# A change to a kernel

A Trainium2 kernel in raw Bass. Each change is traced through the code before it is run; then its result is given, and at the end why.

## The inputs

From the reference program:

~~~python
kernel_name = 'mk_metaformer_d4_conv_nhwc256_r4_afb31f'
~~~

The reference program's inputs, by name, type and shape:

~~~text
x: float32 [16, 16, 16, 64]
L0_conv_w1: float32 [64]
L0_conv_b1: float32 [1]
L0_conv_w2: float32 [64]
L0_conv_b2: float32 [1]
L0_conv_w3: float32 [64]
L0_conv_b3: float32 [1]
L0_ffn_attention_mask: float32 [8, 1, 1, 1024]
L0_ffn_wr: float32 [64, 1]
L0_ffn_br: float32 [1]
L0_ffn_w1: float32 [64, 256]
L0_ffn_b1: float32 [256]
L0_ffn_w2: float32 [256, 64]
L0_ffn_b2: float32 [64]
L1_conv_om_kernel: float32 [3, 3, 64, 27]
L1_conv_om_bias: float32 [27]
L1_conv_kernel: float32 [576, 64]
L1_conv_bias: float32 [64]
L1_ffn_gate_w: float32 [64, 8]
L1_ffn_gate_b: float32 [8]
L1_ffn_W1: float32 [8, 64, 128]
L1_ffn_b1: float32 [8, 128]
L1_ffn_W2: float32 [8, 128, 64]
L1_ffn_b2: float32 [8, 64]
L2_conv_W: float32 [64, 64]
L2_ffn_router_w: float32 [8, 64]
L2_ffn_w1: float32 [8, 64, 64]
L2_ffn_b1: float32 [8, 64]
L2_ffn_w2: float32 [8, 64, 64]
L2_ffn_b2: float32 [8, 64]
L3_conv_w: float32 [64, 64, 3, 3]
L3_conv_b: float32 [64]
L3_conv_u1: complex64 [64, 1, 1, 1]
L3_conv_u2: complex64 [1, 64, 1, 1]
L3_conv_u3: complex64 [1, 1, 3, 1]
L3_ffn_Wr: float32 [64, 8]
L3_ffn_br: float32 [8]
L3_ffn_ln_g: float32 [8, 64]
L3_ffn_ln_b: float32 [8, 64]
L3_ffn_W1: float32 [8, 64, 256]
L3_ffn_b1: float32 [8, 256]
L3_ffn_W2: float32 [8, 256, 64]
L3_ffn_b2: float32 [8, 64]
~~~

## The kernel

This version passes the check below. Parts that the changes do not touch are left out, as marked.

~~~python
from contextlib import ExitStack
import concourse.bass as bass
from concourse import mybir
F32 = mybir.dt.float32
F32R = mybir.dt.float32r
BF16 = mybir.dt.bfloat16
I32 = mybir.dt.int32
ALU = mybir.AluOpType
ACT = mybir.ActivationFunctionType
AX = mybir.AxisListType
P = 128
C = 64
IMG = 16
NT = 4
BLK = NT * P
PIX = IMG * IMG
E = 8
NB = 8
TAPS = 9
KEEP = PIX // 2 - 1
PARTS = 3
HALF = IMG // 2
QUAD = 32
EPS_C, EPS_T = 1e-6, 1e-5
EPS_OF = [EPS_C, EPS_T, EPS_C, EPS_T, EPS_C, EPS_T, EPS_C, EPS_T]
PADDED = (2, 6)
SPLIT0 = {0: 0, 1: 8, 2: 16, 3: 24, 5: 32, 6: 40, 7: 48}
MOE = {3: 8, 5: 4, 7: 16}
CHUNK0 = {1: 0, 3: 16, 5: 80, 7: 112}
MOE0 = {3: 0, 5: 8, 7: 16}
PAIRS = E // 2
# ... lines 32 to 34 left out
SPLITS = {2: 2, 3: 16, 7: 20}
CREDIT = 2
PAIR_CREDIT = 4
def units_of(s):
    if s == 5:
        return [(c,) for c in range(MOE[s])]
    return [(c, c + 1) for c in range(0, MOE[s], 2)]
def weight_of(s, c):
    if s != 7:
        return c
    j, r = c // 4, c % 4
    return 2 * (2 * j + r % 2) + r // 2
def pair_of(s, c):
    return {3: c // 2, 5: c, 7: c // 4}[s]
def metaformer(nc, a, out):
    ctx = ExitStack()
    with ctx:
        def sb(name, shape, dt=F32):
            return ctx.enter_context(nc.sbuf_tensor(name, shape, dt))
        def sem(name):
            return ctx.enter_context(nc.semaphore(name))
        banks = ctx.enter_context(nc.psum_tensor("banks", [P, 8, 512], F32))
        bank = [banks[:, i, :] for i in range(8)]
        X = sb("X", [P, NB * NT, C])
        V = [sb(f"V{u}", [P, NT, C]) for u in range(2)]
        XN = sb("XN", [P, NT, C])
        VT = [sb(f"VT{u}", [C, BLK]) for u in range(2)]
        VS = [sb(f"VS{u}", [P, BLK], F32R) for u in range(2)]
# ... lines 63 to 72 left out
        VP = [sb(f"VP{u}", [P, 2, IMG + 2, IMG + 2], F32R) for u in range(2)]
# ... lines 74 to 85 left out
        before = sb("before", [P, 2, PIX])
# ... lines 87 to 125 left out
        XV = sb("XV", [P, NT, C])
        tmp = sb("tmp", [P, NT, C])
        cwide_rows = sb("cwide", [P, PAIRS * BLK])
        OMK = view(cwide_rows, 1536, (TAPS, 3 * TAPS))
# ... lines 130 to 134 left out
        KC = sb("KC", [P, TAPS, C])
# ... lines 136 to 142 left out
        HB = [sb(f"HB{u}", [P, NT * TAPS, P], BF16) for u in range(2)]
        HT = sb("HT", [P, 2, 2, BLK], BF16)
        XR = sb("XR", [P, 3, BLK])
        S = view(scratch, 0, (3, 2, BLK))
        Z = [view(region, u * NT * TAPS * C, (NT, TAPS * C)) for u in range(2)]
# ... lines 148 to 179 left out
        VM = [sb(f"VM{u}", [P, PIX]) for u in range(2)]
# ... lines 181 to 199 left out
        U = sb("U", [C, 3, TAPS + 1])
# ... lines 201 to 244 left out
        omt_psum = sem("omt_psum")
        omt_ready = sem("omt_ready")
        yt_ready = sem("yt_ready")
        y_turned = sem("y_turned")
# ... lines 249 to 284 left out
        ht_psum = sem("ht_psum")
        ht_ready = sem("ht_ready")
        xr_psum = sem("xr_psum")
        xr_ready = sem("xr_ready")
# ... lines 289 to 305 left out
        def row(ap):
            return ap.rearrange("(o n) -> o n", o=1)
        def col(ap):
            return ap.rearrange("(n o) -> n o", o=1)
        def bcast(ap, n):
            return row(ap).to_broadcast([n, ap.shape[0]])
# ... lines 312 to 357 left out
        def trips(eng, s, body):
            with eng.Fori(0, NB // 2 - 1) as i:
                body(i, s, s, 0)
            body(NB // 2 - 1, s, s + 1, NB)
        ctx.enter_context(nc.allow_non_contiguous_dma(reason="small vectors onto partitions"))
        block = ctx.enter_context(nc.Block())
        def pair(p):
            return banks[:, 2 + 2 * p:4 + 2 * p, :]
        def turned_hats(j):
            return bank[7][:, j * BLK // 2:(j + 1) * BLK // 2].bitcast(BF16)
        def inside(u, j, h):
            return VP[u][j * C:(j + 1) * C, :, 1 + h * IMG // 2:1 + (h + 1) * IMG // 2, 1:IMG + 1]
# ... lines 370 to 390 left out
            def link(ins):
                steps[0] += 1
                ins.then_inc(pool_step, 1)
                pool.wait_ge(pool_step, steps[0])
# ... lines 395 to 431 left out
            def add(out, x, y):
                link(pool.tensor_tensor(out, x, y, ALU.add))
            def sub(out, x, y):
                link(pool.tensor_tensor(out, x, y, ALU.subtract))
            def mul(out, x, y):
                link(pool.tensor_tensor(out, x, y, ALU.mult))
            def sum3(out, v):
                part = [v[:, :, j] if len(v.shape) == 3 else v[:, :, :, j] for j in range(3)]
                add(out, part[0], part[1])
                add(out, out, part[2])
            def over(v, n, axis):
                w = v.rearrange("p (o h w) -> p o h w", o=1, h=1) if axis == 0 else v.rearrange("p (o h w) -> p o h w", o=1, w=1)
                return w.to_broadcast([P, n, 3, 3])
            mhw = Mm[:].rearrange("p r (h w) -> p r h w", h=3)
            cp4 = cp[:].rearrange("p a r (h w) -> p a r h w", h=3)
            def products(v, axis):
                for r2 in range(2):
                    ins = pool.tensor_tensor(cp4[:, :, r2], mhw, over(v[:, r2], 2, axis), ALU.mult)
                link(ins)
            def d_step():
                products(vc, 1)
                sub(cs[:, 0], cp[:, 1, 0], cp[:, 0, 1])
                add(cs[:, 1], cp[:, 0, 0], cp[:, 1, 1])
                sum3(dc[:, 0], cs[:].rearrange("p r (h w) -> p r w h", h=3))
# ... lines 456 to 475 left out
            def times_q(t):
                for r2 in range(2):
                    ins = pool.tensor_tensor(cp[0:C, r2], t[:, r2:r2 + 1, 0:TAPS].to_broadcast([C, 2, TAPS]), qv[0:C], ALU.mult)
                link(ins)
            def sum9(out):
                v = cs[0:C].rearrange("p r (h w) -> p r h w", h=3)
                add(cs3[0:C], v[:, :, :, 0], v[:, :, :, 1])
                add(cs3[0:C], cs3[0:C], v[:, :, :, 2])
                add(out[:], cs3[0:C, :, 0], cs3[0:C, :, 1])
                add(out[:], out[:], cs3[0:C, :, 2])
            def squares(count):
                mul(sqv[:, 0:count], dc[:, 0:count], dc[:, 0:count])
                add(sq3[:, 0:count], sqv[:, 0:count, 0], sqv[:, 0:count, 1])
                sum3(nsq[:, 0:count], sq3[:, 0:count])
# ... lines 490 to 516 left out
            def rewind():
                pool.sem_clear(pool_step)
                steps[0] = 0
            def sigma_start():
                pool.wait_ge(sigma_loaded, 16 * len(sigma_loads))
                link(pool.tensor_scalar(vb[:, 1:2], vb[:, 1:2], -1.0, None, ALU.mult))
                link(pool.tensor_copy(vc[:], ubc[:].rearrange("p h r -> p r h")))
                pool.nop().then_inc(ch_req, 1)
            def sigma_matrix():
                pool.wait_ge(ch_act, 2)
                link(pool.tensor_copy(Mm[:].rearrange("p r k -> p (r k)"), msum[:, 0:2 * TAPS]))
                rewind()
            def sigma():
                d_step()
                squares(1)
                link(pool.tensor_tensor(nrm[:, 0:1], nsq[:, 0:1], half[:, 0:1], ALU.pow))
                link(pool.tensor_scalar(scl[:, 0:1], nrm[:, 0:1], 1e-12, None, ALU.add))
                link(pool.tensor_tensor(scl[:, 1:2], nsq[:, 0:1], minus1[:, 0:1], ALU.pow))
                pool.tensor_tensor(invsig[:], scl[:, 0:1], scl[:, 1:2], ALU.mult).then_inc(sig_ready, 1)
            def prep(b, s):
                if s == 8:
                    return
                pool.wait_ge(var_ready, b + (NB * s + 1))
                pool.tensor_tensor(rstd[:], vareps[:], neghalf[:], ALU.pow).then_inc(rstd_ready, 1)
            def prep_token(b, s):
                if s == 7:
                    pool.wait_ge(var2_ready, b + 1)
                    pool.tensor_tensor(rstd[:], vareps[:], neghalf[:], ALU.pow).then_inc(rstd2_ready, 1)
            def powers(m, s):
                pool.wait_ge(lg_ready, m + 1)
                if s == 3:
                    pool.tensor_tensor(ex[:].rearrange("p t e -> p (t e)"), euler[:],
                                       lg[:].rearrange("p t e -> p (t e)"), ALU.pow).then_inc(ex_ready, 1)
                else:
                    pool.tensor_tensor(ex2[:], euler[:, 0:NT], m2[:], ALU.pow).then_inc(ex_ready, 1)
# ... lines 552 to 585 left out
            def split(hi, raw, lo, first=None):
                link(pool.tensor_copy(hi, raw))
                pool.tensor_tensor(lo, raw, (first or hi).bitcast(F32), ALU.subtract).then_inc(split_ready, 1)
# ... lines 589 to 612 left out
                    powers(MOE0[s], s)
                prep(1, s)
                prep_token(1, s)
                if s == 0:
                    front()
                    rewind()
                if s == 1:
                    pool.wait_ge(w_loaded, 16 * len(loads))
                    split(KC_hi[:], KC[:].rearrange("p k f -> p (k f)"), KC_lo[:])
                    split(OMK_cols[:, :, 0, 0:3 * TAPS], OMK, OMK_cols[:, :, 1, 0:3 * TAPS])
                    rewind()
                if s == 6:
                    sigma()
                    rewind()
                trips(pool, s, body)
        @block.scalar
        def _(act):
            def copy_turned(dst, ready):
                for h in range(2):
                    ins = act.activation(dst.rearrange("c (m h n) -> c m h n", m=2, h=2)[:, :, h, :],
                                         bank[6][h * C:(h + 1) * C, 0:2 * P].rearrange("c (m n) -> c m n", m=2), ACT.Copy)
                ins.then_inc(ready, 1)
            def copy_padded(u, ready):
                for h in range(2):
                    ins = act.activation(inside(u, 0, h), bank[6][h * C:(h + 1) * C, 0:2 * P].rearrange("c (m y x) -> c m y x", m=2, x=IMG),
                                         ACT.Copy)
                ins.then_inc(ready, 1)
            def pad(b, s, u):
                act.wait_ge(vt_ready, b + (NB * s + 1))
                act.activation(VP[u][:, :, 1:IMG + 1, 1:IMG + 1],
                               VS[u][:].rearrange("c (m y x) -> c m y x", m=2, y=IMG), ACT.Copy).then_inc(vp_ready, 1)
            def prep_router(b, s, u):
                act.wait_ge(v_turned, b + (NB * s + 1 + CREDIT))
                if s == 4:
                    act.activation(VM[u][:], bank[6][:, 0:PIX], ACT.Copy).then_inc(vt_ready, 1)
                if s == 7:
                    copy_turned(VT[u][:], vt_ready)
            def prep(b, s, u, padded=True, routed=False):
                if not routed:
                    prep_router(b, s, u)
                if s == 7:
                    act.wait_ge(xn_turned, b + 1)
                if s == 6:
                    copy_padded(u, hi_ready)
                elif s in SPLIT0:
                    copy_turned(VS[u][0:C], hi_ready)
                if s == 2 and padded:
                    pad(b, s, u)
            def taps_of(at, v):
                n = (TAPS + 1 - v) // 2
                return at[v * C:(v + 1) * C, 256:256 + 2 * n].rearrange("p (j r) -> p r j", r=2)
            def places(t, v):
                return t.rearrange("p r (j v) -> p r j v", v=2)[:, :, 0:(TAPS + 1 - v) // 2, v]
            def slot1(n, at):
                act.wait_ge(ch_pe, n * 3 + 3)
                for v in range(2):
                    ins = act.activation(places(T1[:], v), taps_of(at, v), ACT.Copy)
                ins.then_inc(ch_act, 1)
            def slot2(n, at):
                act.wait_ge(ch_pe, n * 3 + 4)
                for v in range(2):
                    act.activation(places(U[:, 0:1, :], v), taps_of(at, v)[:, 1:2, :], ACT.Copy, scale=-1.0)
                for v in range(2):
                    ins = act.activation(places(U[:, 1:3, :], v), taps_of(at, v), ACT.Copy)
                ins.then_inc(ch_act, 1)
            def slot3(n, at):
                act.wait_ge(ch_pe, n * 3 + 5)
                act.activation(msum[:], at[:, 280:280 + 2 * TAPS + 4], ACT.Copy).then_inc(ch_act, 1)
            def prep_ahead(i, u, s, s_next, wrap):
                if u == 0 and s_next < 8:
                    prep(i * 2 + 2 - wrap, s_next, 0)
                elif u == 1 and not wrap:
                    prep(i * 2 + 3, s, 1)
            def gate_stage(i, s, s_next, wrap):
                for u in range(2):
                    b = i * 2 + u
                    act.wait_ge(a_bias, b + 1)
                    for t in range(NT):
                        ins = act.activation(Ex[:, t, :], bank[2 * u][:, (t // 2) * PIX:(t // 2 + 1) * PIX], ACT.Exp,
                                             bias=ebias[:, t:t + 1], scale=x1[:, t:t + 1],
                                             accum_out=den[:, t:t + 1])
                    ins.then_inc(a_exp, 1)
                    (slot1 if u == 0 else slot3)(i + STEP0[s], bank[7])
                    act.wait_ge(a_feat, b + 1)
                    act.activation(egate[:], feats[:], ACT.Exp, scale=-1.0).then_inc(a_gate, 1)
                    if u == 0:
                        slot2(i + STEP0[s], bank[7])
                    prep_ahead(i, u, s, s_next, wrap)
            def hidden(i, u, s, c, func, bias):
                per = 2 if s == 1 else MOE[s]
                n = i * (2 * per) + (CHUNK0[s] + u * per + c)
                act.wait_ge(h_psum, n + 1)
                act.wait_ge(l2_done, n + 1)
                slot = (u * per + c) % 4
                act.activation(hid[:, slot, :], bank[c % 2][:, :], func, bias=bias).then_inc(h_ready, 1)
            def topk_stage(i, s, s_next, wrap):
                for u in range(2):
                    b = i * 2 + u
                    for c in range(2):
                        hidden(i, u, s, c, ACT.Gelu_apprx_tanh, b1b[:, c:c + 1])
                    act.wait_ge(b_ranked, i * 2 + (u + 1))
                    for t in range(NT):
                        ins = act.activation(Sg[:, t, :], wrow[:, (t // 2) * PIX:(t // 2 + 1) * PIX], ACT.Sign,
                                             bias=wneg[:, t:t + 1], accum_out=signs[u][:, t:t + 1])
                    ins.then_inc(b_signs, 1)
                    (slot1 if u == 0 else slot3)(i + STEP0[s], bank[7])
                    act.wait_ge(l2_done, i * 4 + (2 * u + 2 + 4))
                    act.wait_ge(pair_turned, b + 1)
                    act.activation(ct[:], bank[5][:, :], ACT.Identity, bias=b2b[:]).then_inc(pair_copied, 1)
                    if u == 0:
                        slot2(i + STEP0[s], bank[7])
                    prep_ahead(i, u, s, s_next, wrap)
            def offsets_out(b):
                act.wait_ge(omt_psum, b + 1)
                act.activation(omt[:], bank[7][0:2 * QUAD, :], ACT.Identity, bias=omb[:]).then_inc(omt_ready, 1)
            def hats_start(b):
                act.wait_ge(om_ready, b + 1)
                om = bank[7][:, 0:P].rearrange("p (t f) -> p t f", t=NT)
                act.activation(offs[:], om[:, :, 0:2 * TAPS], ACT.Copy)
                act.activation(emask[:], om[:, :, 2 * TAPS:3 * TAPS], ACT.Exp, scale=-1.0).then_inc(emask_ready, 1)
            def hats_abs(b):
                flat = hats[:].rearrange("p a n g -> p (a n g)")
                act.wait_ge(dist_ready, b + 1)
                act.activation(flat, flat, ACT.Abs).then_inc(dist_abs, 1)
            def hats_relu(b):
                flat = hats[:].rearrange("p a n g -> p (a n g)")
                act.wait_ge(dist_abs, b + 1)
                act.activation(flat, flat, ACT.Relu, bias=1.0, scale=-1.0).then_inc(hat_made, 1)
            def hats_part(g, v, q):
                act.wait_ge(hat_ready, g + (q + 1))
                act.activation(HB[v][:].rearrange("p n (a r) -> p a n r", a=4)[:, :, :, HALF * q:HALF * (q + 1)],
                               (hats if q == 0 else rest)[:], ACT.Copy).then_inc(hb_ready, 1)
            def z_out(g, v, t, p):
                act.wait_ge(z_psum, g + 1)
                act.activation(Z[v][:, t, :].rearrange("p (h n) -> p h n", h=2),
                               pair(p)[:, :, 0:TAPS * C // 2], ACT.Copy).then_inc(z_copied, 1)
            def ht_out(g, slot, taps):
                act.wait_ge(ht_psum, g + 1)
                act.activation(HT[:, slot, 0:taps, :].rearrange("r k n -> r (k n)"),
                               bank[7][:, 0:taps * BLK // 2].bitcast(BF16), ACT.Copy).then_inc(ht_ready, 1)
            def xr_out(n, k):
                act.wait_ge(xr_psum, n + 1)
                act.wait_ge(s_ready, n + 1)
                act.activation(XR[:, k % 3, :], bank[0][:, :], ACT.Copy).then_inc(xr_ready, 1)
            def deform_start(s):
                for u in range(2):
                    gaps = HB[u][:].rearrange("p n (a r) -> p (n a) r", a=4)[:, :, PARTS * HALF:]
                    act.activation(gaps, ones[:, 0:1].rearrange("p (n o) -> p n o", o=1).to_broadcast([P, 4 * NT * TAPS, QUAD - PARTS * HALF]),
                                   ACT.Copy, scale=0.0)
                offsets_out(0)
                z_out(0, 0, 0, 0)
                hats_start(0)
                z_out(1, 0, 1, 1)
                hats_abs(0)
                hats_relu(0)
                prep(1, s, 1)
                for t in range(2, NT):
                    z_out(t, 0, t, t % 2)
                hats_part(0, 0, 0)
                hats_part(0, 0, 1)
                ht_out(0, 0, 2)
                xr_out(0, 0)
                ht_out(1, 1, 2)
                xr_out(1, 1)
                offsets_out(1)
            def deform_stage(i, s, s_next, wrap):
                for u in range(2):
                    b = i * 2 + u
                    v = 1 - u
                    more = u == 0 or not wrap
                    n = i * (2 * TAPS) + u * TAPS
                    g = i * 10 + 5 * u
                    z = i * (2 * NT) + (u + 1) * NT
                    hb = i * 4 + 2 * (u + 1)
                    if more:
                        hats_start(b + 1)
                    xr_out(n + 2, 2)
                    if more:
                        z_out(z, v, 0, v)
                        hats_abs(b + 1)
                    ht_out(g + 2, (5 * u + 2) % 2, 2)
                    xr_out(n + 3, 3)
                    slot1(b + STEP0[s], bank[6])
                    if more:
                        hats_relu(b + 1)
                    ht_out(g + 3, (5 * u + 3) % 2, 2)
                    xr_out(n + 4, 4)
                    if more:
                        z_out(z + 1, v, 1, v)
                    if u == 0:
                        prep(i * 2 + 2 - wrap, s_next, 0, padded=False)
                    elif not wrap:
                        prep(i * 2 + 3, s, 1, padded=False)
                    xr_out(n + 5, 5)
                    if more:
                        hats_part(hb, v, 0)
                    ht_out(g + 4, (5 * u + 4) % 2, 1)
                    xr_out(n + 6, 6)
                    if more:
                        z_out(z + 2, v, 2, v)
                        hats_part(hb, v, 1)
                    xr_out(n + 7, 7)
                    slot2(b + STEP0[s], bank[6])
                    if not wrap:
                        pad(b + 2, s, u)
                    xr_out(n + 8, 8)
                    if more:
                        ht_out(g + 5, (5 * u + 5) % 2, 2)
                        z_out(z + 3, v, 3, v)
                    slot3(b + STEP0[s], bank[6])
                    if more:
                        xr_out(n + 9, 9)
                        ht_out(g + 6, (5 * u + 6) % 2, 2)
                        xr_out(n + 10, 10)
                    if not wrap:
                        offsets_out(b + 2)
            def gelus(i, u, s, unit):
                per = MOE[s]
                for c in unit:
                    n = i * (2 * per) + (CHUNK0[s] + u * per + c)
                    w = weight_of(s, c)
                    act.wait_ge(h_psum, n + 1)
                    act.wait_ge(l2_done, n + 1)
                    act.activation(hid[:, c % 4, :], bank[c % 2][:, :], ACT.Gelu, bias=b1[s][:, w:w + 1]).then_inc(h_ready, 1)
            def cw_out(m):
                act.wait_ge(cw_turned, m + 1)
                act.activation(cwT[:], bank[4][0:2 * E, :], ACT.Copy).then_inc(cwt_ready, 1)
            def wide_out(p, j):
                act.wait_ge(wide_psum, p + 1)
                act.wait_ge(pair_used, p + 1)
                act.activation(cwide[:, j, :], bank[4][:, :], ACT.Copy).then_inc(wide_copied, 1)
            def expert_start(s):
                if s == 7:
                    act.wait_ge(set_vec, 4)
                gelus(0, 0, s, units_of(s)[0])
                cw_out(MOE0[s])
                prep(1, s, 1)
            def expert_stage(i, s, s_next, wrap):
                units = units_of(s)
                for u in range(2):
                    m = i * 2 + (MOE0[s] + u)
                    p = i * (2 * PAIRS) + (PAIR0[s] + u * PAIRS)
                    more = u == 0 or not wrap
                    for q, unit in enumerate(units):
                        j = pair_of(s, unit[0])
                        if q == 0 or pair_of(s, units[q - 1][0]) != j:
                            wide_out(p + j, j)
                        if q + 1 < len(units):
                            gelus(i, u, s, units[q + 1])
                        if s in STEP0 and q == 0:
                            (slot1 if u == 0 else slot3)(i + STEP0[s], bank[6])
                        if s in STEP0 and u == 0 and q == 2:
                            slot2(i + STEP0[s], bank[6])
                        if s == 7 and more and not (wrap and u == 0) and q == 5:
                            prep_router(i * 2 + (u + 2), s, u)
                    if u == 0 and s_next < 8:
                        prep(i * 2 + 2 - wrap, s_next, 0, routed=(s == 7))
                    elif u == 1 and not wrap:
                        prep(i * 2 + 3, s, 1, routed=(s == 7))
                    if more:
                        cw_out(m + 1)
                        gelus(i, u + 1, s, units[0])
            def similarities(m, u):
                for j in range(2):
                    act.wait_ge(e_psum, m + (j + 1))
                    act.activation(relu[u][:, j, :], bank[2 * u + j][:, :], ACT.Relu).then_inc(relu_ready, 1)
                act.wait_ge(relu_ready, m + 2)
                act.activation(sim[u].rearrange("p m n -> p (m n)"), relu[u].rearrange("p m n -> p (m n)"),
                               ACT.Square).then_inc(sim_ready, 1)
            def attention_stage(i, s, s_next, wrap):
                for u in range(2):
                    if u == 0 or not wrap:
                        similarities(i * 4 + 2 * (u + 1), 1 - u)
                    act.wait_ge(ya_psum, i * 2 + (u + 1))
                    act.activation(ya[:], bank[4 + u][:, 0:PIX], ACT.Copy).then_inc(ya_ready, 1)
                    prep_ahead(i, u, s, s_next, wrap)
            def conv_stage(i, s, s_next, wrap):
                for u in range(2):
                    prep_ahead(i, u, s, s_next, wrap)
            act.preload_act_table(ACT.Exp)
            for dst, src in sigma_loads:
                act.dma_start(dst, src).then_inc(sigma_loaded, 16)
            for dst, src in gate_loads[C]:
                act.dma_start(dst, src).then_inc(gate_loaded, 16)
            prep(0, 0, 0)
            act.wait_ge(ko_loaded, 16)
            slot2(-1, bank[5])
            act.wait_ge(ch_pe, 2)
            act.activation(msum[:, 0:2 * TAPS], bank[5][:, 280:280 + 2 * TAPS], ACT.Copy).then_inc(ch_act, 1)
            act.activation(Ko_taps[:], Ko[:].rearrange("o i k -> o k i"), ACT.Copy).then_inc(set_act, 1)
            prep(1, 0, 1)
            trips(act, 0, gate_stage)
            act.preload_act_table(ACT.Gelu_apprx_tanh)
            prep(1, 1, 1)
            trips(act, 1, topk_stage)
            act.preload_act_table(ACT.Exp)
            deform_start(2)
            trips(act, 2, deform_stage)
            act.preload_act_table(ACT.Gelu)
            for s, stage in enumerate((expert_stage, attention_stage, expert_stage, conv_stage, expert_stage), 3):
                if s in MOE:
                    expert_start(s)
                else:
                    prep(1, s, 1)
                if s == 4:
                    similarities(0, 0)
                trips(act, s, stage)
        @block.tensor
        def _(pe):
            pe.sem_inc(v_turned, CREDIT)
            pe.sem_inc(l2_done, 4)
            pe.sem_inc(pair_turned, 1)
            pe.sem_inc(s_used, 3)
            pe.wait_ge(consts_ready, 1)
            pe.wait_ge(ko_loaded, 16)
            for k in range(TAPS):
                ins = pe.transpose(bank[k // 8][0:C, (k % 8) * C:(k % 8 + 1) * C], Ko[:, :, k], ident[0:C, 0:C])
            ins.then_inc(set_pe, 1)
            def turned_weights():
                pe.transpose(bank[5][0:C, 0:E], wgrow[:], ident[0:E, 0:E])
                for j in range(2):
                    ins = pe.transpose(bank[5][0:C, E * (j + 1):E * (j + 2)], lng[:, j, :], ident[0:E, 0:E])
                ins.then_inc(set_pe, 1)
            def last_bias():
                pe.wait_ge(set_vec, 3)
# ... lines 938 to 951 left out
            def contract(vec, at):
                m = at[:, 280:280 + 2 * TAPS].rearrange("p (r k) -> p r k", r=2)
                pe.matmul(m, vec[:, 0:1].to_broadcast([C, P]), U[:, 0:2, 0:TAPS], start=True, stop=False)
                pe.matmul(m, vec[:, 1:2].to_broadcast([C, P]), U[:, 1:3, 0:TAPS], start=False, stop=True).then_inc(ch_pe, 1)
            def slot1(n, at, part=None):
                if part != 1:
                    pe.wait_ge(ch_req, n * 3 + 1)
                    pe.matmul(at[:, 276:277], ones[0:C, 0:P], ones[0:C, 0:1], start=True, stop=True)
                times(Ko_taps, va, at, part)
            def slot2(n, at, part=None):
                if part != 1:
                    pe.wait_ge(ch_act, n * 3 + 3)
                    pe.wait_ge(ch_req, n * 3 + 2)
                    pe.matmul(at[:, 298:300], ones[0:C, 0:P], bsq[:], start=True, stop=True)
                times(Ki, vb, at, part)
            def slot3(n, at):
                pe.wait_ge(ch_act, n * 3 + 4)
                pe.wait_ge(ch_req, n * 3 + 3)
                pe.matmul(at[:, 300:302], ones[0:C, 0:P], asq[:], start=True, stop=True)
                contract(au, at)
            def sigma_start():
                pe.wait_ge(set_vec, 1)
                pe.wait_ge(ch_req, 1)
                times(Ki, vb, bank[5])
                pe.wait_ge(ch_act, 1)
                pe.wait_ge(sigma_loaded, 16 * len(sigma_loads))
                contract(va, bank[5])
            def turn_v(b, s, u):
                if s or not isinstance(b, int) or b:
                    pe.wait_ge(vt_ready, b + NB * s)
                if s == 7 and (not isinstance(b, int) or b):
                    pe.wait_ge(xt_ready, b)
                pe.wait_ge(v_ready, b + (NB * s + 1))
                for m in range(2):
                    ins = pe.transpose(bank[6][:, m * P:(m + 1) * P], V[u][:, 2 * m:2 * m + 2, :].rearrange("p t c -> p (t c)"),
                                       ident[:])
                ins.then_inc(v_turned, 1)
            def turn_xn(b, s, u):
                if s == 7:
                    pe.wait_ge(xn_ready, b + 1)
                    pe.wait_ge(vt_ready, b + (NB * s + 1))
                    for m in range(2):
                        ins = pe.transpose(bank[6][:, m * P:(m + 1) * P], XN[:, 2 * m:2 * m + 2, :].rearrange("p t c -> p (t c)"),
                                           ident[:])
                    ins.then_inc(xn_turned, 1)
            def prep(b, s, u):
                turn_v(b, s, u)
                turn_xn(b, s, u)
            def prep_ahead(part, i, u, s, s_next, wrap):
                if u == 0 and s_next < 8:
                    part(i * 2 + 2 - wrap, s_next, 0)
                elif u == 1 and not wrap:
                    part(i * 2 + 3, s, 1)
            def exact(out, hi, lo, u):
                pe.matmul(out, hi, VS[u][:], start=True, stop=False)
                return pe.matmul(out, lo, VS[u][:], start=False, stop=True)
            def tokens(u, t):
                return VS[u][:, t * P:(t + 1) * P].bitcast(F32)
            def gate_rows(u):
                for j in range(2):
                    exact(bank[2 * u + j][:, :], rep_hi[:, j, :], rep_lo[:, j, :], u)
            def gate_cols(u):
                for t in range(NT):
                    ins = pe.matmul(bank[4 + u][:, t:t + 1], tokens(u, t), gcol[:, 1:2], start=True, stop=True)
                ins.then_inc(a_rows, 1)
            def gate_start(s):
                pe.wait_ge(vt_ready, 1)
                gate_rows(0)
                pe.wait_ge(gate_loaded, 16 * (len(gate_loads[0]) + len(gate_loads[C])))
                gate_cols(0)
                prep(1, s, 1)
                pe.wait_ge(set_act, 1)
                pe.wait_ge(ch_act, 2)
            def gate_stage(i, s, s_next, wrap):
                for u in range(2):
                    b = i * 2 + u
                    (slot1 if u == 0 else slot3)(i + STEP0[s], bank[7])
                    if u == 0 or not wrap:
                        pe.wait_ge(vt_ready, b + 2)
                        pe.wait_ge(block_done, b + 2)
                        gate_rows(1 - u)
                        gate_cols(1 - u)
                    if u == 0:
                        slot2(i + STEP0[s], bank[7])
                    prep_ahead(prep, i, u, s, s_next, wrap)
            def topk_stage(i, s, s_next, wrap):
                for u in range(2):
                    b = i * 2 + u
                    pe.wait_ge(vt_ready, b + (NB * s + 1))
                    pe.wait_ge(block_done, b + (NB * s + 1))
                    exact(bank[2 + u][:, :], rep_hi[:, 2, :], rep_lo[:, 2, :], u).then_inc(b_row, 1)
                    for c in range(2):
                        pe.wait_ge(h_ready, i * 4 + (2 * u + c + 1))
                        exact(bank[c][:, :], W1_hi[1][:, c, :], W1_lo[1][:, c, :], u).then_inc(h_psum, 1)
                    (slot1 if u == 0 else slot3)(i + STEP0[s], bank[7])
                    pe.wait_ge(h_ready, i * 4 + (2 * u + 2 + CREDIT))
                    for c in range(2):
                        pe.matmul(bank[5][c * C:(c + 1) * C, :], W2b[:, c, :], hid[:, 2 * u + c, :],
                                  start=True, stop=True, skip_group_check=True).then_inc(l2_done, 1)
                    pe.wait_ge(pair_copied, b + 1)
                    pe.wait_ge(block_done, b + (NB * s + CREDIT))
                    for t in range(NT):
                        ins = pe.matmul(bank[4][:, t * C:(t + 1) * C], ct[:, t * P:(t + 1) * P], fold[:],
                                        start=True, stop=True)
                    ins.then_inc(pair_turned, 1)
                    if u == 0:
                        slot2(i + STEP0[s], bank[7])
                    if u == 1 and wrap:
                        pe.wait_ge(ch_act, i * 3 + (3 * STEP0[s] + 5))
                    prep_ahead(prep, i, u, s, s_next, wrap)
            def window(u, m, k):
                return VP[u][:, m, k // 3:k // 3 + IMG, k % 3:k % 3 + IMG]
            def offsets(v):
                om = bank[7][0:2 * QUAD, :]
                for k in range(TAPS):
                    ins = pe.matmul(om, OMK_cols[:, k, :, :].rearrange("p j f -> p (j f)"), window(v, slice(0, 2), k),
                                    start=(k == 0), stop=(k == TAPS - 1))
                ins.then_inc(omt_psum, 1)
            def turn_offsets():
                for t in range(NT):
                    ins = pe.matmul(bank[7][:, QUAD * t:QUAD * (t + 1)], omt[:, t * P:(t + 1) * P], fold_quads[:],
                                    start=True, stop=True)
                ins.then_inc(om_ready, 1)
            def turn_output(dst):
                for h in range(2):
                    ins = pe.transpose(dst.rearrange("p (m h c) -> p h m c", m=2, h=2)[:, h], yt[:, h * P:(h + 1) * P], ident[:])
                ins.then_inc(y_turned, 1)
            def z_tile(v, t, p):
                n = TAPS * C // 2
                for h in range(2):
                    for j, kernel in enumerate((KC_hi, KC_lo)):
                        ins = pe.matmul(pair(p)[:, h, 0:n], VS[v][:, t * P:(t + 1) * P], kernel[:, h * n:(h + 1) * n],
                                        start=(j == 0), stop=(j == 1))
                ins.then_inc(z_psum, 1)
            def turn(k0, taps, v):
                for j in range(taps):
                    for t in range(NT):
                        ins = pe.transpose(turned_hats(j)[:, t * P:(t + 1) * P], HB[v][:, t * TAPS + k0 + j, :], identb[:])
                ins.then_inc(ht_psum, 1)
            def spread_tap(slot, j, p):
                quads = ((slice(0, QUAD), pair(p)[:, 0, :]), (slice(QUAD, 2 * QUAD), pair(p)[:, 1, :]),
                         (slice(2 * QUAD, 4 * QUAD), bank[0][:, :]))
                for q, (rows, out) in enumerate(quads):
                    ins = pe.matmul(out, spread[rows, :], HT[rows, slot, j, :], start=True, stop=True)
                    if q:
                        ins.then_inc((None, yr_psum, xr_psum)[q], 1)
            def gather(n, k, v):
                pe.wait_ge(s_ready, n + 1 + 3)
                for h in range(2):
                    for m in range(2):
                        ins = pe.matmul(bank[1][m * C:(m + 1) * C, 0:PIX], Z[v][:, 2 * m + h, k * C:(k + 1) * C],
                                        S[:, k % 3, h, m * PIX:(m + 1) * PIX], start=(k == 0 and h == 0),
                                        stop=(k == TAPS - 1 and h == 1), skip_group_check=True)
                ins.then_inc(s_used, 1)
            def deform_start(s):
                pe.wait_ge(split_ready, SPLITS[s])
                pe.wait_ge(vp_ready, 1)
                offsets(0)
                z_tile(0, 0, 0)
                pe.wait_ge(omt_ready, 1)
                turn_offsets()
                z_tile(0, 1, 1)
                prep(1, s, 1)
                for t in range(2, NT):
                    pe.wait_ge(z_copied, t - 1)
                    z_tile(0, t, t % 2)
                pe.wait_ge(emask_ready, 1)
                pe.wait_ge(vp_ready, 2)
                pe.wait_ge(hb_done, 1)
                pe.wait_ge(hb_ready, 2)
                turn(0, 2, 0)
                pe.wait_ge(ht_ready, 1)
                pe.wait_ge(z_copied, NT - 1)
                spread_tap(0, 0, 0)
                turn(2, 2, 0)
                pe.wait_ge(xr_ready, 1)
                pe.wait_ge(z_copied, NT)
                spread_tap(0, 1, 1)
                pe.wait_ge(ht_ready, 2)
                offsets(1)
            def deform_stage(i, s, s_next, wrap):
                for u in range(2):
                    b = i * 2 + u
                    v = 1 - u
                    more = u == 0 or not wrap
                    n = i * (2 * TAPS) + u * TAPS
                    g = i * 10 + 5 * u
                    z = i * (2 * NT) + (u + 1) * NT
                    step = b + STEP0[s]
                    def z_next(t, k):
                        pe.wait_ge(s_ready, n + (k + 1 + 3))
                        z_tile(v, t, (u + k) % 2)
                    def spread_on(k):
                        turned, j = (k // 2, k % 2) if k < TAPS else (5, k - TAPS)
                        pe.wait_ge(ht_ready, g + (turned + 1))
                        pe.wait_ge(xr_ready, n + k)
                        pe.wait_ge(s_ready, n + (k - 2 + 1 + 3))
                        if more and k in (3, 5, 7, 9):
                            pe.wait_ge(z_copied, z + (k - 1) // 2)
                        spread_tap((5 * u + turned) % 2, j, (u + k) % 2)
                    def turn_pair(p):
                        pe.wait_ge(ht_ready, g + p)
                        turn(2 * p, 1 if p == 4 else 2, u)
                    pe.wait_ge(block_done, b + (NB * s + CREDIT))
                    gather(n, 0, u)
                    if more:
                        pe.wait_ge(omt_ready, b + 2)
                        turn_offsets()
                    spread_on(2)
                    slot1(step, bank[6], 0)
                    if more:
                        z_next(0, 1)
                    gather(n + 1, 1, u)
                    if more:
                        pe.wait_ge(emask_ready, b + 2)
                    turn_pair(2)
                    spread_on(3)
                    slot1(step, bank[6], 1)
                    gather(n + 2, 2, u)
                    turn_pair(3)
                    spread_on(4)
                    if more:
                        z_next(1, 3)
                    gather(n + 3, 3, u)
                    pe.wait_ge(ch_act, step * 3 + 3)
                    if u == 0:
                        prep(i * 2 + 2 - wrap, s_next, 0)
                    elif not wrap:
                        prep(i * 2 + 3, s, 1)
                    spread_on(5)
                    gather(n + 4, 4, u)
                    turn_pair(4)
                    spread_on(6)
                    pe.wait_ge(vt_ready, b + (NB * s + 3) if more else NB * s + NB + 1)
                    slot2(step, bank[6], 0)
                    if more:
                        z_next(2, 5)
                    gather(n + 5, 5, u)
                    spread_on(7)
                    slot2(step, bank[6], 1)
                    gather(n + 6, 6, u)
                    spread_on(8)
                    if more:
                        pe.wait_ge(hb_ready, i * 4 + 2 * (u + 2))
                        pe.wait_ge(hb_done, b + 2)
                        pe.wait_ge(ht_ready, g + 5)
                        turn(0, 2, v)
                        z_next(3, 7)
                    gather(n + 7, 7, u)
                    slot3(step, bank[6])
                    if more:
                        spread_on(9)
                        pe.wait_ge(ht_ready, g + 6)
                        turn(2, 2, v)
                    gather(n + 8, 8, u)
                    if more:
                        spread_on(10)
                    pe.wait_ge(yt_ready, b + 1)
                    turn_output(bank[1][:, PIX:2 * PIX])
                    if not wrap:
                        pe.wait_ge(vp_ready, b + 3)
                        pe.wait_ge(ht_ready, g + 7)
                        offsets(u)
            def logits(m, s, u):
                for t in range(NT):
                    v = VT[u][:, t * P:(t + 1) * P] if s == 7 else tokens(u, t)
                    ins = pe.matmul(bank[7][:, E * t:E * (t + 1)], v, Wg[s][:], start=True, stop=True)
                ins.then_inc(logits_ready, 1)
            def warm(out, count):
                for _ in range(count):
                    pe.matmul(out, ident[:], before[:].rearrange("p t n -> p (t n)"), start=True, stop=True)
            def first(i, u, s, unit):
                per = MOE[s]
                for c in unit:
                    n = i * (2 * per) + (CHUNK0[s] + u * per + c)
                    w = weight_of(s, c)
                    pe.wait_ge(h_ready, n + 1)
                    exact(bank[c % 2][:, :], W1_hi[s][:, w, :], W1_lo[s][:, w, :], u % 2).then_inc(h_psum, 1)
            def second(i, u, s, q):
                per, units = MOE[s], units_of(s)
                unit = units[q]
                j = pair_of(s, unit[0])
                p = i * (2 * PAIRS) + (PAIR0[s] + u * PAIRS + j)
                opens = q == 0 or pair_of(s, units[q - 1][0]) != j
                closes = q + 1 == len(units) or pair_of(s, units[q + 1][0]) != j
                pe.wait_ge(h_ready, i * (2 * per) + (CHUNK0[s] + u * per + unit[-1] + 1 + CREDIT))
                if opens:
                    pe.wait_ge(pair_used, p + (PAIR_CREDIT - 1))
                for c in unit:
                    w = weight_of(s, c)
                    h = c % 2
                    y = bank[2 + j % 2][:, :] if s == 5 else bank[2 + j % 2][h * C:(h + 1) * C, :]
                    ins = pe.matmul(y, W2[s][:, w, :], hid[:, c % 4, :], start=opens, stop=closes, skip_group_check=True)
                    ins.then_inc(l2_done, 1)
            def turn_cw(m, p, u):
                pe.wait_ge(cw_ready, m + 1)
                pe.wait_ge(wide_copied, p + 1)
                for t in range(NT):
                    ins = pe.transpose(bank[4][0:2 * E, t * P:(t + 1) * P], cw[u][:, t, :].bitcast(F32), ident[:])
                ins.then_inc(cw_turned, 1)
            def widen(m, p, j):
                if j == 0:
                    pe.wait_ge(cwt_ready, m + 1)
                else:
                    pe.wait_ge(wide_copied, p + 1)
                pe.matmul(bank[4][:, :], select[:, j, :], cwT[:], start=True, stop=True).then_inc(wide_psum, 1)
            def turn_back(b, m, s, u):
                pe.wait_ge(sum_ready, m + 1)
                pe.wait_ge(block_done, b + (NB * s + CREDIT))
                for t in range(NT):
                    ins = pe.matmul(bank[5][:, t * C:(t + 1) * C], summed[u][:, t * P:(t + 1) * P], fold[:],
                                    start=True, stop=True)
                ins.then_inc(out_psum, 1)
            def expert_start(s):
                if s == 7:
                    pe.wait_ge(xt_ready, 1)
                else:
                    pe.wait_ge(vt_ready, NB * s + 1)
                if s != 5:
                    pe.wait_ge(split_ready, SPLITS[s])
                first(0, 0, s, units_of(s)[0])
                pe.wait_ge(vt_ready, NB * s + 1)
                logits(MOE0[s], s, 0)
                if s == 3:
                    turned_weights()
                warm(bank[4], 2)
                pe.wait_ge(lg_ready, MOE0[s] + 1)
                if s == 3:
                    last_bias()
                warm(bank[4], 2)
                turn_cw(MOE0[s], PAIR0[s], 0)
                prep(1, s, 1)
            def expert_stage(i, s, s_next, wrap):
                units = units_of(s)
                for u in range(2):
                    b = i * 2 + u
                    m = b + MOE0[s]
                    p = i * (2 * PAIRS) + (PAIR0[s] + u * PAIRS)
                    more = u == 0 or not wrap
                    for q, unit in enumerate(units):
                        j = pair_of(s, unit[0])
                        if q == 0 or pair_of(s, units[q - 1][0]) != j:
                            widen(m, p + j, j)
                        if q + 1 < len(units):
                            first(i, u, s, units[q + 1])
                        if q == 0 and more:
                            pe.wait_ge(vt_ready, b + (NB * s + 2))
                            pe.wait_ge(lg_ready, m + 1)
                            logits(m + 1, s, 1 - u)
                        second(i, u, s, q)
                        if s in STEP0 and q == 0:
                            if not more:
                                pe.wait_ge(vt_ready, NB * (s + 1) + 1)
                            (slot1 if u == 0 else slot3)(i + STEP0[s], bank[6])
                        if s in STEP0 and u == 0 and q == 2:
                            slot2(i + STEP0[s], bank[6])
                        if s == 7 and q == 5:
                            prep_ahead(turn_v, i, u, s, s_next, wrap)
                    if s in STEP0:
                        pe.wait_ge(ch_act, i * 3 + (3 * STEP0[s] + (4 if u == 0 else 5)))
                    if s != 7:
                        prep_ahead(turn_v, i, u, s, s_next, wrap)
                    prep_ahead(turn_xn, i, u, s, s_next, wrap)
                    if more:
                        turn_cw(m + 1, p + PAIRS, 1 - u)
                        if s == 7:
                            pe.wait_ge(xt_ready, b + 2)
                        first(i, u + 1, s, units[0])
# ... lines 1320 to 1333 left out
            def attention_start(s):
                attention_products(0)
                prep(1, s, 1)
# ... lines 1337 to 1358 left out
            def convolve(b, u):
                pe.wait_ge(vt_ready, b + (6 * NB + 1))
                pe.wait_ge(yt_ready, b + (NB - 1))
                for k in range(TAPS):
                    ins = pe.matmul(bank[4 + u][:, :], Ki_cols[:, k, :, :].rearrange("p j o -> p (j o)"),
                                    window(u, slice(0, 2), k), start=(k == 0), stop=(k == TAPS - 1))
                ins.then_inc(y_ready, 1)
            def conv_start(s):
                convolve(0, 0)
                prep(1, s, 1)
# ... lines 1369 to 1405 left out
            def mark(ins):
                steps[0] += 1
                ins.then_inc(vec_step, 1)
            def settle():
                vec.wait_ge(vec_step, steps[0])
            def link(ins):
                mark(ins)
                settle()
            def rewind():
                if steps[0]:
                    settle()
                vec.sem_clear(vec_step)
                steps[0] = 0
# ... lines 1419 to 1423 left out
            def kernel_columns():
                vec.wait_ge(set_pe, 1)
                mark(vec.tensor_copy(Ki[:, 0:8, :].rearrange("i k o -> i (k o)"), bank[0][0:C, :]))
                mark(vec.tensor_copy(Ki[:, 8, :], bank[1][0:C, 0:C]))
                settle()
                vec.nop().then_inc(set_vec, 1)
# ... lines 1430 to 1459 left out
            def later_weights():
                vec.wait_ge(w_loaded, 16 * len(loads))
                link(vec.tensor_copy(W1_hi[1][:], W1[1]))
                vec.tensor_tensor(W1_lo[1][:], W1[1], W1_hi[1][:].bitcast(F32), ALU.subtract).then_inc(set_vec, 1)
                rewind()
            def turned_weights():
                vec.wait_ge(set_pe, 2)
                for rows in (slice(0, C), slice(C, P)):
                    mark(vec.tensor_copy(Wg[5][rows], bank[5][0:C, 0:E]))
                    mark(vec.tensor_copy(lngT[rows], bank[5][0:C, E:3 * E].rearrange("c (j e) -> c j e", j=2)))
                settle()
                vec.nop().then_inc(set_vec, 1)
            def last_bias():
                vec.wait_ge(set_pe, 3)
                vec.tensor_tensor(b1[7][:], b1[7][:], bank[5][:, PIX:PIX + MOE[7]], ALU.add).then_inc(set_vec, 1)
# ... lines 1475 to 1482 left out
            def prep_stats(b, s):
                if s == 0 and not isinstance(b, int):
                    vec.wait_ge(x_loaded, 16 * (NB - 2))
                stats_of(lambda t: X[:, bass.ds(b * NT + t, 1), :].rearrange("p o c -> p (o c)"), EPS_OF[s], var_ready)
            def prep_norm(b, s, u):
                prep_values(b, s, u)
                prep_token(b, s, u)
# ... lines 1490 to 1531 left out
            def split_behind(i, u, s, s_next, wrap):
                if u == 0:
                    prep_split(i * 2 + 1, s, 1)
                elif wrap:
                    prep_split(0, s_next, 0)
                else:
                    prep_split(i * 2 + 2, s, 0)
            def xblock(b):
                return X[:, bass.ds(b * NT, NT), :]
# ... lines 1541 to 1620 left out
            def hats_masked(b):
                vec.wait_ge(hat_made, b + 1)
                settle()
                link(vec.tensor_tensor(hats[:, 0:2], hats[:, 0:2],
                                       mask[:].rearrange("p t (k o e) -> p o (t k) e", o=1, e=1).to_broadcast([P, 2, NT * TAPS, HALF]),
                                       ALU.mult))
                vec.nop().then_inc(hat_ready, 1)
# ... lines 1628 to 1642 left out
            def products(n, k, p):
                vec.wait_ge(yr_psum, n + 1)
                vec.wait_ge(xr_ready, n + 1)
                vec.wait_ge(s_used, n + 1)
                xr = XR[:, k % 3, :].rearrange("p (o n) -> p o n", o=1).to_broadcast([P, 2, BLK])
                vec.tensor_tensor(S[:, k % 3], pair(p), xr, ALU.mult).then_inc(s_ready, 1)
# ... lines 1649 to 1659 left out
            def deform_stage(i, s, s_next, wrap):
                for u in range(2):
                    b = i * 2 + u
                    v = 1 - u
                    more = u == 0 or not wrap
                    ahead = (i * 2 + 2 - wrap, s_next, 0) if u == 0 else (i * 2 + 3, s, 1)
                    n = i * (2 * TAPS) + u * TAPS
                    hb = i * 4 + 2 * (u + 1)
                    def product(k):
                        products(n + k, k, (u + k) % 2)
                    if more:
                        prep_stats(*ahead[0:2])
                        hats_distances(b + 1)
                    product(2)
                    if more:
                        prep_norm(*ahead)
                    product(3)
                    if more:
                        hats_masked(b + 1)
                    product(4)
                    if more:
                        prep_split(*ahead)
                    product(5)
                    if more:
                        hats_rest(hb, v)
                    product(6)
                    if more:
                        hats_last(hb, v)
                    product(7)
                    product(8)
                    if more:
                        product(9)
                    vec.wait_ge(s_used, n + (TAPS + 3))
                    vec.tensor_scalar(yt[:], bank[1][:, 0:PIX], kcb[:], None, ALU.add).then_inc(yt_ready, 1)
                    vec.wait_ge(y_turned, b + 1)
                    vec.tensor_tensor(xblock(b), xblock(b), bank[1][:, PIX:2 * PIX].rearrange("p (t c) -> p t c", t=NT),
                                      ALU.add).then_inc(block_done, 1)
                    if more:
                        product(10)
                    rewind()
                    vec.wait_ge(block_done, b + (NB * s + 1 + CREDIT))
            def wide(ap):
                return ap.rearrange("p (t o) -> p t o", o=1).to_broadcast([P, NT, E])
# ... lines 1703 to 1802 left out
            def scale_of(u):
                return inv2[u][:].rearrange("p (t o) -> p t o", o=1).to_broadcast([P, NT, C])
# ... lines 1805 to 1861 left out
_SPLIT = {"L3_conv_u1": "u1", "L3_conv_u2": "u2", "L3_conv_u3": "u3"}
_UNUSED = ("L0_ffn_attention_mask",)
def kernel(**inputs):
# ... lines 1865 to 1870 left out
    for name, value in inputs.items():
# ... lines 1872 to 1878 left out
        args[name] = nc.dram_tensor(f"in_{name}", v.shape, _mybir.dt.from_np(v.dtype), kind="ExternalInput").ap()
    out = nc.dram_tensor("out_0", inputs["x"].shape, _mybir.dt.float32, kind="ExternalOutput").ap()
# ... lines 1881 to 1884 left out
~~~

## The check

Each version is built for the chip and then run in the instruction-level simulator with its race detector on. The run must end, and the outputs must be finite and agree with the reference within bounds. A version can fail by a data race, a semaphore race, a deadlock, NaN or inf, wrong values, a read of memory that it has not written, or a refusal by the build. The simulator fills memory that was never written with NaN and refuses most reads of bytes that still belong to an earlier tile.

## Change 1, to the kernel above

~~~diff
--- before.py
+++ after.py
@@ -770,11 +770,11 @@
                     z_out(t, 0, t, t % 2)
                 hats_part(0, 0, 0)
                 hats_part(0, 0, 1)
+                offsets_out(1)
                 ht_out(0, 0, 2)
                 xr_out(0, 0)
                 ht_out(1, 1, 2)
                 xr_out(1, 1)
-                offsets_out(1)
             def deform_stage(i, s, s_next, wrap):
                 for u in range(2):
                     b = i * 2 + u
@@ -1117,6 +1117,8 @@
                     z_tile(0, t, t % 2)
                 pe.wait_ge(emask_ready, 1)
                 pe.wait_ge(vp_ready, 2)
+                offsets(1)
+                pe.wait_ge(omt_ready, 2)
                 pe.wait_ge(hb_done, 1)
                 pe.wait_ge(hb_ready, 2)
                 turn(0, 2, 0)
@@ -1127,8 +1129,6 @@
                 pe.wait_ge(xr_ready, 1)
                 pe.wait_ge(z_copied, NT)
                 spread_tap(0, 1, 1)
-                pe.wait_ge(ht_ready, 2)
-                offsets(1)
             def deform_stage(i, s, s_next, wrap):
                 for u in range(2):
                     b = i * 2 + u
~~~

### Trace

1. Hunks, in order.
 - ACT `deform_start`: `offsets_out(1)` moves ahead of `ht_out(0, 0, 2)`. It reads bank 7 rows 0:64, writes `omt`, waits `omt_psum`, increments `omt_ready`.
 - PE `deform_start`: `offsets(1)` and a new `pe.wait_ge(omt_ready, 2)` go in after `vp_ready` 2. Bank 7, `VP[1]`, `omt_psum`.
 - PE `deform_start`: the tail `pe.wait_ge(ht_ready, 2)` and `offsets(1)` are removed.

2. Does the moved `offsets(1)` overwrite bank 7 data still needed? Before it, `turn_offsets()` put block 0's offsets in bank 7 columns 0:128. ACT's `hats_start(0)` reads them twice, and the second read carries `.then_inc(emask_ready, 1)`. PE waits `emask_ready` 1 first. The Trainium skill's PSUM page gives ScalarE's queue as strict FIFO, so the earlier `offs` copy precedes the increment. No other printed reader of those columns appears; vector's `hats_distances` is left out. Closed on the printed lines by `emask_ready`.

3. Are the operands of `offsets(1)` ready? `window(1, ...)` reads `VP[1]`, filled by `pad` in ACT's `prep(1, s, 1)`, whose increment makes `vp_ready` 2. PE waits for 2. `OMK_cols` was covered by `split_ready`. Closed.

4. Can ACT overwrite `omt` while block 0's `turn_offsets` still reads it? `offsets_out(1)` waits `omt_psum` 2, incremented by the last matmul of `offsets(1)`, issued after `turn_offsets`. Matmuls start and complete in program order per the skill's TensorE page. Closed.

5. Can the new wait deadlock? PE blocks at `omt_ready` 2. ACT reaches `offsets_out(1)` after `z_out` for t = 0..3, `hats_abs`, `hats_relu`, `prep(1)` and two `hats_part`. The `z_tile` matmuls and `v_turned` precede PE's new stop. `hats_part` needs `hat_ready` 1 and 2 from vector, whose printed `hats_masked` waits `hat_made`, an ACT increment. The rest of that chain is left out, but nothing printed in it needs `turn(0, 2, 0)`. After `omt_ready` 2, PE makes the first turn, and ACT's `ht_out(0)` follows. No cycle among the printed lines.

6. Is `turn(0, 2, 0)` safe after `offsets(1)` in bank 7? The wait on `omt_ready` 2 means ACT has finished reading rows 0:64. Then `turn(2, 2, 0)` waits `ht_ready` 1. Both close.

7. What did the removed `ht_ready` 2 protect? It stood after `turn(2, 2, 0)`, whose output ACT reads in `ht_out(1, 1, 2)`: bank 7 columns 0:512, all 128 partitions. The next bank 7 write by PE is now in `deform_stage` at i=0, u=0:
 `gather(n, 0, u)`, then `pe.wait_ge(omt_ready, b + 2)`, then `turn_offsets()`, writing columns 0:128 on all partitions.
 With b=0 that wait asks for 2. Formerly the second `omt_ready` increment came after `ht_out(1)` on ACT; now it comes before `ht_out(0)`, and PE has already passed it. So it orders nothing here.

8. Does another wait order `ht_out(1)` before this `turn_offsets`? PE's waits after `turn(2, 2, 0)` are:
 - `xr_ready` 1, from `xr_out(0, 0)`, which precedes `ht_out(1)` on ACT.
 - `z_copied` 4, from an earlier `z_out`.
 - `block_done` 18, which counts the 16 blocks of the two earlier stages plus a credit of 2.
 - `s_ready` 4 in `gather(0, 0, 0)`: with the three-slot credit implied by `xr_out`'s `s_ready` n+1, that is product 0. `products(0)` waits `yr_psum` 1, `xr_ready` 1, `s_used` 1; none requires `ht_out(1)`.
 `spread_on(2)` does wait `ht_ready` 2, but stands after `turn_offsets()`. Vector's `deform_start` is left out; the printed product waits do not supply the order.
 The ACT read of bank 7 and the PE write of the same bytes are therefore unordered. The skill's PSUM page also states that two engines on one bank and quadrant at once collide.

9. Trips before the last: `offsets_out(b + 2)` follows `ht_out(g + 6)` on ACT, and `offsets(u)` waits `ht_ready` g+7. With g=0 that is 7, covering taps 2 and 3 of the next block. Those turns stay safe; the last block skips `turn_offsets` since `more` is false. The hole is only at the loop's entry.

10. Forecast: the first fault is the unordered pair in step 8, ACT's `ht_out(1, 1, 2)` read against PE's first in-loop `turn_offsets()` write in bank 7. It holds by lack of ordering whatever the timing, and a race detector should report it before any damaged hat values reach an output.

Verdict before the run: it fails with a data race (chance of passing: 5 in 100).

### Result

The version failed with a data race.

~~~text
PsumBankConflict: PSUM bank conflict (core 0): PE WRITE(banks) and the earlier Activation READ(banks) both use PSUM bank 7, partitions 0-31, and nothing orders them: the earlier instruction is Activation instruction #220 and engine PE is only synchronized with Activation instructions through #219.
Prior Instruction I-1913 : ACT Activation wait:S[ht_psum]>=2 out=[dt.bfloat16@HT_set+1024:[[2048, 128], [1, 1024]]] in=[dt.bfloat16@banks_set+7168:[[8192, 128], [1, 1024]], 0, 1, 0] func=ActivationFunctionType.Copy  update:S[ht_ready]++1
Current Instruction I-3633 :  PE Matmult wait:S[omt_ready]>=R[PE_tmp_3630] out=[dt.float32@banks_set+3584:[[4096, 128], [1, 32]]] in=[dt.float32@fold_quads_set:[[32, 64], [1, 32]], dt.float32@omt_set:[[512, 64], [1, 128]]] start_tensor_calc=True stop_tensor_calc=True tile_size=(64, 128) tile_position=(0, 0) 
~~~

## Trying a fix

Steps 7 and 8 found it: I-1913 (`ht_psum` >= 2, bank 7) is `ht_out(1, 1, 2)`, Activation #220; I-3633 is the first `turn_offsets()`, whose `omt_ready` 2 covers only through #219. The removed `ht_ready` 2 is the lost order; it must return without moving `offsets(1)`.

~~~diff
--- before.py
+++ after.py
@@ -1130,4 +1130,5 @@
                 pe.wait_ge(z_copied, NT)
                 spread_tap(0, 1, 1)
+                pe.wait_ge(ht_ready, 2)
             def deform_stage(i, s, s_next, wrap):
                 for u in range(2):
~~~

`ht_ready` 2 is incremented by `ht_out(1, 1, 2)` itself, so PE cannot reach `turn_offsets()` before that read of bank 7 ends. Its inputs, `turn(2, 2, 0)` and the work behind `xr_out(0, 0)`, are issued before the wait, as in the passing kernel, so no cycle appears. The moved `offsets(1)` keeps `emask_ready` 1 in front and `omt_ready` 2 behind. The left-out vector start is the remaining risk, a small one. Chance of passing: 93 in 100.

The patched version passed the check.

The run confirms that `ht_ready` 2 supplies the missing order; the patched version was not run on a chip. The patch cures the fault and keeps both moves. The try's "`omt_ready` 2 covers only through #219" is false: `offsets_out(1)` now stands before `ht_out(0, 0, 2)` and `xr_out(0, 0)`, so `omt_ready` 2 does not reach that far. It is `xr_ready` 1, raised by the copy of `xr_out(0, 0)` directly in front of `ht_out(1, 1, 2)`, that brings PE to #219.

## Why change 1 failed

The rule that decides the case is the Trainium skill's PSUM page's: two engines on one bank and quadrant must be ordered. Before the change two things protected the entry to the loop: PE's own `ht_ready` 2, and `omt_ready` 2, which ACT raised after `ht_out(1, 1, 2)`. A chip is exposed to a collision error if the two accesses overlap, and to wrong hat values if the write lands before the read has ended; neither was run on a chip.

The trace in hindsight. The forecast was right. Step 7 decided it, with step 8 ruling out the other waits. Step 8's figures recount: `block_done` 0 + 16 + 2 = 18, `s_ready` 0 + 1 + 3 = 4, and neither reaches `ht_out(1, 1, 2)`. Step 9's 7 at g=0 also holds. Steps 2, 5 and 8 rested partly on vector code that is left out; step 8's doubt is settled by the message, and the patched version ran to its end, which settles step 5's deadlock doubt for the simulator only.

To carry over. When a consumer's copy is moved earlier on its queue, list which later waits on its semaphore had also covered the instructions it now precedes, and check the first reuse of the shared PSUM bank after any removed wait.
